# A change to a kernel

A Trainium2 kernel in raw Bass for eight cores. Each change is traced through the code before it is run; then its result is given, and at the end why.

## The inputs

The reference program's inputs, by name, type and shape, before any split over the cores:

~~~text
x: float32 [16, 512, 256]
adj: float32 [16, 512, 512]
nodemask: float32 [16, 512]
L0_gnn_Wq_w: float32 [256, 256]
L0_gnn_Wq_b: float32 [256]
L0_gnn_Wk_w: float32 [256, 256]
L0_gnn_Wk_b: float32 [256]
L0_gnn_Wv_w: float32 [256, 256]
L0_gnn_Wv_b: float32 [256]
L1_gnn_Wqk: float32 [256, 512]
L1_gnn_Wv: float32 [256, 256]
~~~

## The kernel

This version passes the check below.

~~~python
from contextlib import ExitStack
import numpy as np
import concourse.bass as bass
from concourse import mybir
F32 = mybir.dt.float32
F32R = mybir.dt.float32r
ALU = mybir.AluOpType
ACT = mybir.ActivationFunctionType
AX_X = mybir.AxisListType.X
CORES = 8
P = 128
LN_EPS = 1e-5
DMA = 16
class Graph:
    def __init__(self, number):
        self.number = number
    def count(self, per, k):
        return self.number * per + k
def graph_layers_kernel(nc, x, adj, adjT, nodemask, wq_cols, wk, wvT, bv, wqkT, wv1, out):
    B, N, D = x.shape
    T = N // P
    KD = D // P
    VC = D + 2
    C_BK = KD * (D + 1)
    C_MASK = C_BK + KD
    INV_SCALE = 1.0 / float(D) ** 0.5
    WARM_UPS = 19
    assert T == 4 and KD == 2 and B == 2 and wq_cols.shape[1] == C_MASK + B * T
    x_rows = x.rearrange("b (t p) d -> b p t d", p=P)
    adj_rows = adj.rearrange("b (t p) j -> b p t j", p=P)
    adjT_rows = adjT.rearrange("b (t p) i -> b p t i", p=P)
    out_rows = out.rearrange("b (t p) d -> b p t d", p=P)
    first, second = Graph(0), Graph(1)
    with ExitStack() as ctx:
        def sb(name, shape, dt=F32):
            return ctx.enter_context(nc.sbuf_tensor(name, shape, dt))
        def sem(name):
            return ctx.enter_context(nc.semaphore(name))
        def f32(t):
            return t.bitcast(F32)
        ps = ctx.enter_context(nc.psum_tensor("ps", [P, 8, 512], F32))
        BANK_WARM, BANK_BIAS, BANK_BQBK, BANK_M0, BANK_M1 = 5, 4, 0, 6, 1
        BANK_TR = 0
        BANK_SPROJ = (2, 6)
        BANK_S2PROJ = (6, 2)
        BANK_V = (4, 5, 6, 7)
        BANK_S = (2, 3, 4, 5)
        BANK_PV = (0, 1, 2, 3)
        BANK_S2 = ((4, 5, 6, 7), (5, 6, 0, 2))
        BANK_V2 = ((4, 1, 3, 2), (5, 6, 4, 0))
        BANK_SMALL = 7
        m1_psum_rows = ps[:, BANK_M1, :].rearrange("p (k d) -> p k d", k=KD)
        def small(n, col, width):
            at = n.number * 256 + col
            return ps[:, BANK_SMALL, at:at + width]
        MAX_COL, SUM_COL = P, P + 8
        def score_bank(t):
            return ps[:, BANK_S[t]]
        def v2_tile(n, t):
            return ps[:, BANK_V2[n.number][t], 0:D]
        ident, ones, neg_half = sb("ident", [P, P]), sb("ones", [P, P]), sb("neg_half", [P, T])
        wk_sb, wq_sb = sb("wk_sb", [P, KD * D]), sb("wq_sb", [P, C_MASK + B * T])
        wk_rows = wk_sb[:].rearrange("p (k d) -> p k d", k=KD)
        wq_bq = wq_sb[:, 0:C_BK].rearrange("p (k d) -> p k d", k=KD)
        bk_col, mask_col = wq_sb[:, C_BK:C_MASK], wq_sb[:, C_MASK:C_MASK + B * T]
        mask_scaled = sb("mask_scaled", [P, B, T])
        bqbk_1, bqbk_col = sb("bqbk_1", [P, 1]), sb("bqbk_col", [P, 1])
        wvT_sb, wqkT_sb, wv1_sb = sb("wvT_sb", [P, KD, D]), sb("wqkT_sb", [P, 2 * KD, D]), sb("wv1_sb", [P, KD, D])
        bv_all = sb("bv_all", [P, D])
        M0h, M0l = sb("M0h", [P, KD, D], F32R), sb("M0l", [P, KD, D], F32R)
        wqkh, wqkl = sb("wqkh", [P, 2 * KD, D], F32R), sb("wqkl", [P, 2 * KD, D], F32R)
        M1h, M1l = sb("M1h", [P, KD, D], F32R), sb("M1l", [P, KD, D], F32R)
        Wvh, Wvl = sb("Wvh", [P, KD, VC], F32R), sb("Wvl", [P, KD, VC], F32R)
        W1h, W1l = sb("W1h", [P, KD, D], F32R), sb("W1l", [P, KD, D], F32R)
        sbias, bqbk = sb("sbias", [P, KD]), sb("bqbk", [P, 1])
        x_in = [sb(f"x_in{i}", [P, T, D]) for i in range(B)]
        adjT_in = [sb(f"adjT_in{i}", [P, T, N]) for i in range(B)]
        adj_in = [sb(f"adj_in{i}", [P, T, N]) for i in range(B)]
        mask_all = [sb(f"mask_all{i}", [P, N]) for i in range(B)]
        x1 = [sb(f"x1_{i}", [P, T, D]) for i in range(B)]
        hT = [(sb(f"hTh{i}", [P, KD, N], F32R), sb(f"hTl{i}", [P, KD, N], F32R)) for i in range(B)]
        h2T = [(sb("h2Th0", [P, KD, N], F32R), sb("h2Tl0", [P, KD, N], F32R)), hT[0]]
        soft = [sb(f"soft{i}", [P, T]) for i in range(B)]
        xn, xn2 = sb("xn", [P, T, D]), sb("xn2", [P, T, D])
        sTh, sTl = sb("sTh", [P, KD, N], F32R), sb("sTl", [P, KD, N], F32R)
        s2Th, s2Tl = sb("s2Th", [P, KD, N], F32R), sb("s2Tl", [P, KD, N], F32R)
        vh, vl = sb("vh", [P, T, VC], F32R), sb("vl", [P, T, D], F32R)
        e_row = sb("e_row", [P, T])
        Ph, Pl = sb("Ph", [P, T, N], F32R), sb("Pl", [P, T, N], F32R)
        row_inv = sb("row_inv", [P, T])
        st1, st2 = sb("st1", [P, T, 6]), sb("st2", [P, T, 6])
        mom1, mom2 = sb("mom1", [P, 4, T]), sb("mom2", [P, 4, T])
        ve1, ve2 = sb("ve1", [P, T]), sb("ve2", [P, T])
        rstd1, rstd2 = sb("rstd1", [P, T]), sb("rstd2", [P, T])
        mean1 = sb("mean1", [P, T])
        nmr1, nmr2 = sb("nmr1", [P, T]), sb("nmr2", [P, T])
        w_products = sb("w_products", [P, T, N])
        w_log = [sb(f"w_log{i}", [P, T]) for i in range(B)]
        max4, neg_max4, neg_max = sb("max4", [T, 1]), sb("neg_max4", [T, P]), sb("neg_max", [P, 1])
        w_exp, w_sum, w_inv = sb("w_exp", [P, T]), sb("w_sum", [P, 1]), sb("w_inv", [P, 1])
        sv = sb("sv", [P, T, D])
        x_landed = [[sem(f"x_landed0{part}") for part in "ab"], [sem("x_landed1")]]
        adjT_landed = [sem(f"adjT_landed{i}") for i in range(B)]
        adj_landed = [sem(f"adj_landed{i}") for i in range(B)]
        mask_landed = [sem(f"mask_landed{i}") for i in range(B)]
        w0_landed, wqk_landed = sem("w0_landed"), sem("wqk_landed")
        wv_landed, wv1_landed, bv_landed = sem("wv_landed"), sem("wv1_landed"), sem("bv_landed")
        ones_ready, const_ready, v_ones = sem("ones_ready"), sem("const_ready"), sem("v_ones")
        mask_ready, bqbk_ready = sem("mask_ready"), sem("bqbk_ready")
        m0_psum, m0h_ready, m0_ready = sem("m0_psum"), sem("m0h_ready"), sem("m0_ready")
        wvh_ready, wvcol_ready, wv_ready = sem("wvh_ready"), sem("wvcol_ready"), sem("wv_ready")
        bias_psum, bias_ready = sem("bias_psum"), sem("bias_ready")
        wqkh_ready, wqkl_ready = sem("wqkh_ready"), sem("wqkl_ready")
        m1_psum, m1h_ready, m1_ready = sem("m1_psum"), sem("m1h_ready"), sem("m1_ready")
        w1h_ready, w1_ready = sem("w1h_ready"), sem("w1_ready")
        stats1, moments1, var1 = sem("stats1"), sem("moments1"), sem("var1")
        var1_half, rstd1_half = sem("var1_half"), sem("rstd1_half")
        rstd1_ready, nmr1_ready, mean1_ready = sem("rstd1_ready"), sem("nmr1_ready"), sem("mean1_ready")
        xn_by_dve, xn_by_act, xbv_ready = sem("xn_by_dve"), sem("xn_by_act"), sem("xbv_ready")
        hT_psum, hTh_ready, hTl_ready = sem("hT_psum"), sem("hTh_ready"), sem("hTl_ready")
        sT_psum, sTh_ready, sTl_ready = sem("sT_psum"), sem("sTh_ready"), sem("sTl_ready")
        v_psum, vh_ready, vl_ready, e_ready = sem("v_psum"), sem("vh_ready"), sem("vl_ready"), sem("e_ready")
        s_psum, exp_ready, p_ready = sem("s_psum"), sem("exp_ready"), sem("p_ready")
        ph_ready, pl_ready = sem("ph_ready"), sem("pl_ready")
        pv_psum, inv_ready, x1_ready = sem("pv_psum"), sem("inv_ready"), sem("x1_ready")
        stats2, moments2, var2 = sem("stats2"), sem("moments2"), sem("var2")
        rstd2_ready, nmr2_ready = sem("rstd2_ready"), sem("nmr2_ready")
        xn2_by_dve, xn2_by_act = sem("xn2_by_dve"), sem("xn2_by_act")
        h2T_psum, h2Th_ready, h2Tl_ready = sem("h2T_psum"), sem("h2Th_ready"), sem("h2Tl_ready")
        s2T_psum, s2Th_ready, s2Tl_ready = sem("s2T_psum"), sem("s2Th_ready"), sem("s2Tl_ready")
        adjm_ready, s2_psum, w_ready = sem("adjm_ready"), sem("s2_psum"), sem("w_ready")
        wlogT_psum = sem("wlogT_psum")
        max4_ready, negmax4_ready = sem("max4_ready"), sem("negmax4_ready")
        max_psum, negmax_ready, wexp_ready = sem("max_psum"), sem("negmax_ready"), sem("wexp_ready")
        sum_psum, winv_ready, soft_ready = sem("sum_psum"), sem("winv_ready"), sem("soft_ready")
        v2_psum, sv_ready = [sem(f"v2_psum{i}") for i in range(B)], sem("sv_ready")
        y_by_pool, y_by_dve, stored = sem("y_by_pool"), sem("y_by_dve"), sem("stored")
        X_PARTS, HALVES, TILES1 = (slice(0, 2), slice(2, 4)), (1, 0), (2, 3, 0, 1)
        DVE_XN1 = T - 1
        ACT_XN2 = T // 2
        block = ctx.enter_context(nc.Block())
        @block.sync
        def _(sp):
            sp.dma_start(x_in[0][:, X_PARTS[1]], x_rows[0][:, X_PARTS[1]]).then_inc(x_landed[0][1], DMA)
            sp.wait_ge(const_ready, 3)
            sp.dma_start(wq_sb[:], wq_cols).then_inc(w0_landed, DMA)
            sp.wait_ge(x_landed[0][1], DMA)
            sp.dma_start(wvT_sb[:], wvT.rearrange("(k p) d -> p k d", p=P)).then_inc(wv_landed, DMA)
            sp.dma_start(x_in[1][:], x_rows[1]).then_inc(x_landed[1][0], DMA)
            sp.dma_start(wqkT_sb[:], wqkT.rearrange("(k p) d -> p k d", p=P)).then_inc(wqk_landed, DMA)
            sp.dma_start(bv_all[:], bv.rearrange("(a d) -> a d", a=1).to_broadcast([P, D])).then_inc(bv_landed, DMA)
            sp.dma_start(adjT_in[0][:], adjT_rows[0]).then_inc(adjT_landed[0], DMA)
            for i in range(B):
                if i > 0:
                    sp.dma_start(wv1_sb[:], wv1.rearrange("(k p) d -> p k d", p=P)).then_inc(wv1_landed, DMA)
                    sp.dma_start(adjT_in[i][:], adjT_rows[i]).then_inc(adjT_landed[i], DMA)
                sp.dma_start(mask_all[i][:], nodemask[i:i + 1, :].to_broadcast([P, N])).then_inc(mask_landed[i], DMA)
                sp.dma_start(adj_in[i][:], adj_rows[i]).then_inc(adj_landed[i], DMA)
            stores = 0
            def store(n, tiles):
                sp.dma_start(out_rows[n.number, :, tiles], x1[n.number][:, tiles]).then_inc(stored, DMA)
                return stores + 1
            for tiles in slice(0, 2), slice(2, 3), slice(3, 4):
                sp.wait_ge(y_by_pool, tiles.stop)
                stores = store(first, tiles)
            for tiles in slice(0, 2), slice(2, 3), slice(3, 4):
                sp.wait_ge(y_by_dve, tiles.stop)
                stores = store(second, tiles)
            sp.wait_ge(stored, stores * DMA)
        @block.gpsimd
        def _(pool):
            def power(ve, rstd, var_sem, var_done, rstd_sem):
                pool.wait_ge(var_sem, var_done)
                nc.gpsimd.tensor_tensor(rstd[:], ve[:], neg_half[:], ALU.pow).then_inc(rstd_sem, 1)
            def power_half(half, tiles):
                pool.wait_ge(var1_half, half + 1)
                nc.gpsimd.tensor_tensor(rstd1[:, tiles], ve1[:, tiles], neg_half[:, tiles], ALU.pow).then_inc(rstd1_half, 1)
            def add_value_bias(n):
                nc.gpsimd.tensor_tensor(x_in[n.number][:], x_in[n.number][:],
                                        bv_all[:].rearrange("p (o d) -> p o d", o=1).to_broadcast([P, T, D]),
                                        ALU.add).then_inc(xbv_ready, 1)
            def mask_adjacency(n):
                pool.wait_ge(adj_landed[n.number], DMA)
                pool.wait_ge(mask_landed[n.number], DMA)
                for t in range(T):
                    adj_t = adj_in[n.number][:, t]
                    nc.gpsimd.tensor_tensor(adj_t, adj_t, mask_all[n.number][:], ALU.mult).then_inc(adjm_ready, 1)
            def add_residual(n, t):
                pool.wait_ge(sv_ready, t + 1)
                x1_t = x1[n.number][:, t]
                nc.gpsimd.tensor_tensor(x1_t, sv[:, t], x1_t, ALU.add).then_inc(y_by_pool, 1)
            nc.gpsimd.memset(ones[:], 1.0).then_inc(ones_ready, 1)
            nc.gpsimd.memset(ident[:], 0.0).then_inc(const_ready, 1)
            nc.gpsimd.memset(neg_half[:], -0.5).then_inc(const_ready, 1)
            pool.wait_ge(const_ready, 2)
            nc.gpsimd.affine_select(out=ident[:], in_=ident[:], compare_op=ALU.not_equal, fill=1.0, base=0,
                                    pattern=[[-1, P]], channel_multiplier=1).then_inc(const_ready, 1)
            for half, part in enumerate(HALVES):
                power_half(half, X_PARTS[part])
            power(ve1, rstd1, var1, 1, rstd1_ready)
            pool.wait_ge(bv_landed, DMA)
            pool.wait_ge(xn_by_dve, DVE_XN1)
            pool.wait_ge(xn_by_act, T - DVE_XN1)
            pool.wait_ge(wqkl_ready, 1)
            add_value_bias(first)
            pool.wait_ge(xn_by_act, T - DVE_XN1 + T)
            add_value_bias(second)
            power(ve2, rstd2, var2, 1, rstd2_ready)
            pool.wait_ge(xn2_by_dve, T - ACT_XN2)
            mask_adjacency(first)
            mask_adjacency(second)
            power(ve2, rstd2, var2, 2, rstd2_ready)
            for t in range(T):
                add_residual(first, t)
        @block.scalar
        def _(act):
            def normalise1(n, t):
                act.wait_ge(nmr1_ready, n.count(1, 1))
                nc.scalar.activation(xn[:, t], x_in[n.number][:, t], ACT.Identity, bias=nmr1[:, t:t + 1],
                                     scale=rstd1[:, t:t + 1]).then_inc(xn_by_act, 1)
            def normalise2(n):
                act.wait_ge(nmr2_ready, n.count(1, 1))
                for t in range(ACT_XN2):
                    nc.scalar.activation(xn2[:, t], x1[n.number][:, t], ACT.Identity, bias=nmr2[:, t:t + 1],
                                         scale=rstd2[:, t:t + 1]).then_inc(xn2_by_act, 1)
            def hT_high(n, k):
                act.wait_ge(hT_psum, n.count(KD, k + 1))
                nc.scalar.activation(hT[n.number][0][:, k], ps[:, BANK_TR + k], ACT.Relu).then_inc(hTh_ready, 1)
            def sT_high(n, k):
                act.wait_ge(sT_psum, n.count(KD, k + 1))
                nc.scalar.activation(sTh[:, k], ps[:, BANK_SPROJ[n.number] + k], ACT.Identity, bias=sbias[:, k:k + 1]
                                     ).then_inc(sTh_ready, 1)
            def v_high(n, pair):
                act.wait_ge(v_psum, n.count(T, 2 * pair + 2))
                tiles, banks = slice(2 * pair, 2 * pair + 2), slice(BANK_V[2 * pair], BANK_V[2 * pair] + 2)
                nc.scalar.activation(vh[:, tiles, 0:D], ps[:, banks, 0:D], ACT.Identity).then_inc(vh_ready, 1)
            def exp_scores(n, t):
                act.wait_ge(s_psum, n.count(T, t + 1))
                act.wait_ge(e_ready, n.count(2, t // 2 + 1))
                nc.scalar.activation(score_bank(t), score_bank(t), ACT.Exp, bias=e_row[:, t:t + 1]).then_inc(exp_ready, 1)
            def P_high(n, t):
                act.wait_ge(p_ready, n.count(T, t + 1))
                nc.scalar.activation(Ph[:, t], score_bank(t), ACT.Identity).then_inc(ph_ready, 1)
            def h2T_high(n, k):
                act.wait_ge(h2T_psum, n.count(KD, k + 1))
                nc.scalar.activation(h2T[n.number][0][:, k], ps[:, BANK_TR + k], ACT.Relu).then_inc(h2Th_ready, 1)
            def s2T_high(n, k):
                act.wait_ge(s2T_psum, n.count(KD, k + 1))
                nc.scalar.activation(s2Th[:, k], ps[:, BANK_S2PROJ[n.number] + k], ACT.Identity).then_inc(s2Th_ready, 1)
            def exp_w(n):
                act.wait_ge(negmax_ready, n.count(1, 1))
                nc.scalar.activation(w_exp[:], w_log[n.number][:], ACT.Exp, bias=neg_max[:], accum_out=w_sum[:]
                                     ).then_inc(wexp_ready, 1)
            def softmax(n):
                act.wait_ge(winv_ready, n.count(1, 1))
                nc.scalar.activation(soft[n.number][:], w_exp[:], ACT.Copy, scale=w_inv[:]).then_inc(soft_ready, 1)
            def softmax_v(n, t):
                act.wait_ge(soft_ready, n.count(1, 1))
                act.wait_ge(v2_psum[n.number], t + 1)
                nc.scalar.activation(sv[:, t], v2_tile(n, t), ACT.Copy, scale=soft[n.number][:, t:t + 1]
                                     ).then_inc(sv_ready, 1)
            nc.scalar.dma_start(x_in[0][:, X_PARTS[0]], x_rows[0][:, X_PARTS[0]]).then_inc(x_landed[0][0], DMA)
            act.wait_ge(const_ready, 3)
            nc.scalar.dma_start(wk_sb[:], wk).then_inc(w0_landed, DMA)
            normalise1(first, TILES1[3])
            act.wait_ge(m0_psum, 1)
            nc.scalar.activation(M0h[:], ps[:, BANK_M0:BANK_M0 + KD, 0:D], ACT.Identity).then_inc(m0h_ready, 1)
            hT_high(first, 0)
            hT_high(first, 1)
            act.wait_ge(wv_landed, DMA)
            nc.scalar.activation(Wvh[:, :, 0:D], wvT_sb[:], ACT.Identity).then_inc(wvh_ready, 1)
            act.wait_ge(bias_ready, 1)
            sT_high(first, 0)
            sT_high(first, 1)
            act.wait_ge(wqk_landed, DMA)
            nc.scalar.activation(wqkh[:], wqkT_sb[:], ACT.Identity).then_inc(wqkh_ready, 1)
            normalise1(second, 0)
            v_high(first, 0)
            normalise1(second, 1)
            v_high(first, 1)
            normalise1(second, 2)
            normalise1(second, 3)
            exp_scores(first, 0)
            exp_scores(first, 1)
            P_high(first, 0)
            hT_high(second, 0)
            hT_high(second, 1)
            P_high(first, 1)
            exp_scores(first, 2)
            exp_scores(first, 3)
            P_high(first, 2)
            P_high(first, 3)
            act.wait_ge(m1_psum, 1)
            nc.scalar.activation(M1h[:], m1_psum_rows, ACT.Identity).then_inc(m1h_ready, 1)
            sT_high(second, 0)
            sT_high(second, 1)
            nc.scalar.activation(mask_scaled[:].rearrange("p b t -> p (b t)"), mask_col, ACT.Copy,
                                 scale=INV_SCALE).then_inc(mask_ready, 1)
            v_high(second, 0)
            v_high(second, 1)
            normalise2(first)
            exp_scores(second, 0)
            exp_scores(second, 1)
            P_high(second, 0)
            h2T_high(first, 0)
            h2T_high(first, 1)
            exp_scores(second, 2)
            P_high(second, 1)
            exp_scores(second, 3)
            P_high(second, 2)
            P_high(second, 3)
            s2T_high(first, 0)
            s2T_high(first, 1)
            normalise2(second)
            h2T_high(second, 0)
            h2T_high(second, 1)
            s2T_high(second, 0)
            s2T_high(second, 1)
            exp_w(first)
            softmax(first)
            for t in range(T - 1):
                softmax_v(first, t)
            exp_w(second)
            softmax_v(first, T - 1)
            softmax(second)
        @block.vector
        def _(dve):
            def stats(n, t):
                nc.vector.bn_stats(st1[:, t], x_in[n.number][:, t]).then_inc(stats1, 1)
            def variance(st, mom, ve, stats_sem, stats_done, mom_sem, mom_done, var_sem):
                dve.wait_ge(stats_sem, stats_done)
                nc.vector.tensor_tensor(mom[:, 0], st[:, :, 1], st[:, :, 4], ALU.add).then_inc(mom_sem, 1)
                nc.vector.tensor_tensor(mom[:, 1], st[:, :, 1], st[:, :, 4], ALU.subtract).then_inc(mom_sem, 1)
                nc.vector.scalar_tensor_tensor(out=mom[:, 2], in0=st[:, :, 2], scalar=D * LN_EPS, in1=st[:, :, 5],
                                               op0=ALU.add, op1=ALU.add).then_inc(mom_sem, 1)
                dve.wait_ge(mom_sem, mom_done + 2)
                nc.vector.scalar_tensor_tensor(out=mom[:, 3], in0=mom[:, 1], scalar=0.25, in1=mom[:, 1],
                                               op0=ALU.mult, op1=ALU.mult).then_inc(mom_sem, 1)
                dve.wait_ge(mom_sem, mom_done + 4)
                nc.vector.scalar_tensor_tensor(out=ve, in0=mom[:, 2], scalar=1.0 / D, in1=mom[:, 3],
                                               op0=ALU.mult, op1=ALU.add).then_inc(var_sem, 1)
            def variance1_half(half, tiles):
                variance(st1[:, tiles], mom1[:, :, tiles], ve1[:, tiles], stats1, 2 * half + 2, moments1, 4 * half, var1_half)
            def variance1_second():
                variance(st1[:], mom1[:], ve1[:], stats1, 2 * T, moments1, 8, var1)
            def variance2(n):
                variance(st2[:], mom2[:], ve2[:], stats2, n.count(T, T), moments2, 4 * n.number, var2)
            def neg_mean_rstd(mom, rstd, nmr, rstd_sem, rstd_done, nmr_sem):
                dve.wait_ge(rstd_sem, rstd_done)
                nc.vector.scalar_tensor_tensor(out=nmr[:], in0=mom[:, 0], scalar=-0.5, in1=rstd[:],
                                               op0=ALU.mult, op1=ALU.mult).then_inc(nmr_sem, 1)
            def normalise2(n):
                dve.wait_ge(nmr2_ready, n.count(1, 1))
                for t in range(ACT_XN2, T):
                    nc.vector.tensor_scalar(xn2[:, t], x1[n.number][:, t], rstd2[:, t:t + 1], nmr2[:, t:t + 1],
                                            ALU.mult, ALU.add).then_inc(xn2_by_dve, 1)
            def relu_low(high, low, k, high_sem, low_sem, n):
                dve.wait_ge(high_sem, n.count(KD, k + 1))
                nc.vector.scalar_tensor_tensor(out=low[:, k], in0=ps[:, BANK_TR + k], scalar=0.0, in1=f32(high[:, k]),
                                               op0=ALU.max, op1=ALU.subtract).then_inc(low_sem, 1)
            def hT_low(n, k):
                relu_low(*hT[n.number], k, hTh_ready, hTl_ready, n)
            def h2T_low(n, k):
                relu_low(*h2T[n.number], k, h2Th_ready, h2Tl_ready, n)
            def sT_low(n, k):
                dve.wait_ge(sTh_ready, n.count(KD, k + 1))
                nc.vector.scalar_tensor_tensor(out=sTl[:, k], in0=ps[:, BANK_SPROJ[n.number] + k], scalar=sbias[:, k:k + 1],
                                               in1=f32(sTh[:, k]), op0=ALU.add, op1=ALU.subtract
                                               ).then_inc(sTl_ready, 1)
            def s2T_low(n, k):
                dve.wait_ge(s2Th_ready, n.count(KD, k + 1))
                nc.vector.tensor_tensor(s2Tl[:, k], ps[:, BANK_S2PROJ[n.number] + k], f32(s2Th[:, k]), ALU.subtract
                                        ).then_inc(s2Tl_ready, 1)
            def v_low(n, pair):
                tiles, banks = slice(2 * pair, 2 * pair + 2), slice(BANK_V[2 * pair], BANK_V[2 * pair] + 2)
                dve.wait_ge(vh_ready, n.count(2, pair + 1))
                nc.vector.tensor_tensor(vl[:, tiles], ps[:, banks, 0:D], f32(vh[:, tiles, 0:D]), ALU.subtract
                                        ).then_inc(vl_ready, 1)
                nc.vector.tensor_scalar(e_row[:, tiles], ps[:, banks, D], bqbk[:], None, ALU.add).then_inc(e_ready, 1)
            def weigh(n, t):
                dve.wait_ge(exp_ready, n.count(T, t + 1))
                if t == 0:
                    dve.wait_ge(adjT_landed[n.number], DMA)
                nc.vector.tensor_tensor(score_bank(t), score_bank(t), adjT_in[n.number][:, t], ALU.mult).then_inc(p_ready, 1)
            def P_low(n, t):
                dve.wait_ge(ph_ready, n.count(T, t + 1))
                nc.vector.tensor_tensor(Pl[:, t], score_bank(t), f32(Ph[:, t]), ALU.subtract).then_inc(pl_ready, 1)
            def residual(n, t):
                bank = BANK_PV[t]
                dve.wait_ge(pv_psum, n.count(T, t + 1))
                nc.vector.reciprocal(row_inv[:, t:t + 1], ps[:, bank, D:D + 1]).then_inc(inv_ready, 1)
                dve.wait_ge(inv_ready, n.count(T, t + 1))
                dve.wait_ge(xbv_ready, n.count(1, 1))
                nc.vector.scalar_tensor_tensor(out=x1[n.number][:, t], in0=ps[:, bank, 0:D],
                                               scalar=row_inv[:, t:t + 1], in1=x_in[n.number][:, t],
                                               op0=ALU.mult, op1=ALU.add).then_inc(x1_ready, 1)
                dve.wait_ge(x1_ready, n.count(T, t + 1))
                nc.vector.bn_stats(st2[:, t], x1[n.number][:, t]).then_inc(stats2, 1)
            def row_score(n, t):
                dve.wait_ge(s2_psum, n.count(T, t + 1))
                dve.wait_ge(adjm_ready, n.count(T, t + 1))
                dve.wait_ge(mask_ready, 1)
                nc.vector.tensor_tensor_reduce(out=w_products[:, t], in0=ps[:, BANK_S2[n.number][t]],
                                               in1=adj_in[n.number][:, t], scale=mask_scaled[:, n.number, t:t + 1], scalar=0.0,
                                               op0=ALU.mult, op1=ALU.add, accum_out=w_log[n.number][:, t:t + 1]
                                               ).then_inc(w_ready, 1)
            def tile_maxima(n):
                dve.wait_ge(wlogT_psum, n.count(1, 1))
                nc.vector.tensor_reduce(max4[:], small(n, 0, P)[0:T], AX_X, ALU.max).then_inc(max4_ready, 1)
                dve.wait_ge(max4_ready, n.count(1, 1))
                nc.vector.tensor_scalar(neg_max4[:], small(n, 0, P)[0:T], max4[:], -1.0, ALU.max, ALU.mult
                                        ).then_inc(negmax4_ready, 1)
            def maximum(n):
                dve.wait_ge(max_psum, n.count(1, 1))
                nc.vector.tensor_reduce(neg_max[:], small(n, MAX_COL, T), AX_X, ALU.min).then_inc(negmax_ready, 1)
            def inverse_sum(n):
                dve.wait_ge(sum_psum, n.count(1, 1))
                nc.vector.reciprocal(w_inv[:], small(n, SUM_COL, 1)).then_inc(winv_ready, 1)
            nc.vector.memset(Wvl[:, :, D:VC].bitcast(F32), 0.0)
            nc.vector.memset(Wvh[:, :, D:VC].bitcast(F32), 0.0)
            nc.vector.memset(vh[:, :, D + 1:VC].bitcast(F32), 0.0)
            nc.vector.memset(vh[:, :, D:D + 1].bitcast(F32), 1.0).then_inc(v_ones, 1)
            def normalise_first(t):
                nc.vector.tensor_scalar(xn[:, t], x_in[0][:, t], mean1[:, t:t + 1], rstd1[:, t:t + 1],
                                        ALU.subtract, ALU.mult).then_inc(xn_by_dve, 1)
            for half, part in enumerate(HALVES):
                tiles = X_PARTS[part]
                dve.wait_ge(x_landed[0][part], DMA)
                for t in range(tiles.start, tiles.stop):
                    stats(first, t)
                variance1_half(half, tiles)
                nc.vector.tensor_scalar(mean1[:, tiles], mom1[:, 0, tiles], 0.5, None, ALU.mult).then_inc(mean1_ready, 1)
            dve.wait_ge(rstd1_half, 1)
            dve.wait_ge(mean1_ready, 2)
            normalise_first(TILES1[0])
            normalise_first(TILES1[1])
            dve.wait_ge(rstd1_half, 2)
            nc.vector.scalar_tensor_tensor(out=nmr1[:, TILES1[3]:TILES1[3] + 1], in0=mom1[:, 0, TILES1[3]:TILES1[3] + 1],
                                           scalar=-0.5, in1=rstd1[:, TILES1[3]:TILES1[3] + 1],
                                           op0=ALU.mult, op1=ALU.mult).then_inc(nmr1_ready, 1)
            normalise_first(TILES1[2])
            dve.wait_ge(m0h_ready, 1)
            nc.vector.tensor_tensor(M0l[:], ps[:, BANK_M0:BANK_M0 + KD, 0:D], f32(M0h[:]), ALU.subtract
                                    ).then_inc(m0_ready, 1)
            hT_low(first, 0)
            hT_low(first, 1)
            dve.wait_ge(w0_landed, 2 * DMA)
            nc.vector.tensor_tensor(bqbk_1[:], bk_col[:, 1:2], wq_bq[:, 1, D:D + 1], ALU.mult).then_inc(bqbk_ready, 1)
            dve.wait_ge(m0_psum, 1)
            nc.vector.tensor_copy(Wvh[:, :, D], ps[:, BANK_M0:BANK_M0 + KD, D]).then_inc(wvcol_ready, 1)
            dve.wait_ge(bqbk_ready, 1)
            nc.vector.scalar_tensor_tensor(out=bqbk_col[:], in0=wq_bq[:, 0, D:D + 1], scalar=bk_col[:, 0:1],
                                           in1=bqbk_1[:], op0=ALU.mult, op1=ALU.add).then_inc(bqbk_ready, 1)
            dve.wait_ge(wvcol_ready, 1)
            nc.vector.tensor_tensor(Wvl[:, :, D], ps[:, BANK_M0:BANK_M0 + KD, D], f32(Wvh[:, :, D]), ALU.subtract
                                    ).then_inc(wv_ready, 1)
            dve.wait_ge(bias_psum, 1)
            nc.vector.tensor_copy(sbias[:], ps[:, BANK_BIAS, 0:KD]).then_inc(bias_ready, 1)
            dve.wait_ge(wvh_ready, 1)
            nc.vector.tensor_tensor(Wvl[:, :, 0:D], wvT_sb[:], f32(Wvh[:, :, 0:D]), ALU.subtract).then_inc(wv_ready, 1)
            dve.wait_ge(x_landed[1][0], DMA)
            stats(second, 0)
            stats(second, 1)
            stats(second, 2)
            stats(second, 3)
            dve.wait_ge(bias_psum, 2)
            nc.vector.tensor_copy(bqbk[:], ps[:, BANK_BQBK, 0:1]).then_inc(bias_ready, 1)
            variance1_second()
            sT_low(first, 0)
            neg_mean_rstd(mom1, rstd1, nmr1, rstd1_ready, 1, nmr1_ready)
            sT_low(first, 1)
            dve.wait_ge(wqkh_ready, 1)
            nc.vector.tensor_tensor(wqkl[:], wqkT_sb[:], f32(wqkh[:]), ALU.subtract).then_inc(wqkl_ready, 1)
            v_low(first, 0)
            v_low(first, 1)
            weigh(first, 0)
            weigh(first, 1)
            P_low(first, 0)
            hT_low(second, 0)
            hT_low(second, 1)
            P_low(first, 1)
            weigh(first, 2)
            weigh(first, 3)
            P_low(first, 2)
            P_low(first, 3)
            dve.wait_ge(m1h_ready, 1)
            nc.vector.tensor_tensor(M1l[:], m1_psum_rows, f32(M1h[:]), ALU.subtract).then_inc(m1_ready, 1)
            sT_low(second, 0)
            sT_low(second, 1)
            for t in range(T):
                residual(first, t)
            variance2(first)
            dve.wait_ge(wv1_landed, DMA)
            nc.vector.tensor_copy(W1h[:], wv1_sb[:]).then_inc(w1h_ready, 1)
            v_low(second, 0)
            neg_mean_rstd(mom2, rstd2, nmr2, rstd2_ready, 1, nmr2_ready)
            normalise2(first)
            v_low(second, 1)
            weigh(second, 0)
            weigh(second, 1)
            P_low(second, 0)
            h2T_low(first, 0)
            h2T_low(first, 1)
            weigh(second, 2)
            P_low(second, 1)
            weigh(second, 3)
            P_low(second, 2)
            P_low(second, 3)
            s2T_low(first, 0)
            s2T_low(first, 1)
            for t in range(T):
                residual(second, t)
            variance2(second)
            dve.wait_ge(w1h_ready, 1)
            nc.vector.tensor_tensor(W1l[:], wv1_sb[:], f32(W1h[:]), ALU.subtract).then_inc(w1_ready, 1)
            row_score(first, 0)
            neg_mean_rstd(mom2, rstd2, nmr2, rstd2_ready, 2, nmr2_ready)
            normalise2(second)
            row_score(first, 1)
            row_score(first, 2)
            row_score(first, 3)
            h2T_low(second, 0)
            h2T_low(second, 1)
            tile_maxima(first)
            s2T_low(second, 0)
            maximum(first)
            s2T_low(second, 1)
            inverse_sum(first)
            for t in range(T):
                row_score(second, t)
            tile_maxima(second)
            maximum(second)
            inverse_sum(second)
            dve.wait_ge(soft_ready, second.count(1, 1))
            for t in range(T):
                dve.wait_ge(v2_psum[second.number], t + 1)
                x1_t = x1[second.number][:, t]
                nc.vector.scalar_tensor_tensor(out=x1_t, in0=v2_tile(second, t), scalar=soft[second.number][:, t:t + 1],
                                               in1=x1_t, op0=ALU.mult, op1=ALU.add).then_inc(y_by_dve, 1)
        @block.tensor
        def _(pe):
            HIGH, LOW = 0, 1
            def accumulate(out_ap, pairs, begins=True, ends=True):
                for i, (stationary, moving) in enumerate(pairs):
                    mm = nc.tensor.matmul(out_ap, stationary, moving, start=begins and i == 0,
                                          stop=ends and i == len(pairs) - 1)
                return mm
            def transposed(src, done):
                for k in range(KD):
                    for t in range(T):
                        mm = nc.tensor.transpose(ps[:, BANK_TR + k, t * P:(t + 1) * P], src[:, t, k * P:(k + 1) * P],
                                                 ident[:])
                    mm.then_inc(done, 1)
            def transpose_first_h():
                for i, t in enumerate(TILES1):
                    if i < DVE_XN1:
                        pe.wait_ge(xn_by_dve, i + 1)
                    else:
                        pe.wait_ge(xn_by_act, i + 1 - DVE_XN1)
                    for k in range(KD):
                        mm = nc.tensor.transpose(ps[:, BANK_TR + k, t * P:(t + 1) * P], xn[:, t, k * P:(k + 1) * P],
                                                 ident[:])
                        if i == T - 1:
                            mm.then_inc(hT_psum, 1)
            def transpose_second_h():
                pe.wait_ge(xn_by_act, T - DVE_XN1 + T)
                transposed(xn, hT_psum)
            def transpose_h2(n):
                pe.wait_ge(xn2_by_act, n.count(ACT_XN2, ACT_XN2))
                pe.wait_ge(xn2_by_dve, n.count(T - ACT_XN2, T - ACT_XN2))
                transposed(xn2, h2T_psum)
            def project(n, weight, h, bank, high_sem, low_sem, done):
                (wh, wl), (hh, hl) = weight, h
                def high(k, q, **ends):
                    cols = slice(k * P, (k + 1) * P)
                    accumulate(ps[:, bank + k], [(wh[:, q, cols], hh[:, q]), (wl[:, q, cols], hh[:, q])],
                               begins=q == 0, ends=False)
                def low(k):
                    cols = slice(k * P, (k + 1) * P)
                    accumulate(ps[:, bank + k], [(wh[:, q, cols], hl[:, q]) for q in range(KD)], begins=False
                               ).then_inc(done, 1)
                pe.wait_ge(high_sem, n.count(KD, 1))
                for k in range(KD):
                    high(k, 0)
                pe.wait_ge(high_sem, n.count(KD, 2))
                for k in range(KD):
                    high(k, 1)
                pe.wait_ge(low_sem, n.count(KD, 2))
                for k in range(KD):
                    low(k)
            def values(n, t):
                rows_t = slice(t * P, (t + 1) * P)
                hh, hl = hT[n.number]
                accumulate(ps[:, BANK_V[t], 0:VC],
                           [pair for q in range(KD) for pair in ((hh[:, q, rows_t], Wvh[:, q]),
                                                                 (hh[:, q, rows_t], Wvl[:, q]),
                                                                 (hl[:, q, rows_t], Wvh[:, q]))]).then_inc(v_psum, 1)
            def scores(n, t):
                if t == 0:
                    pe.wait_ge(sTl_ready, n.count(KD, KD))
                if t == 2:
                    pe.wait_ge(e_ready, n.count(2, 1))
                rows_t = slice(t * P, (t + 1) * P)
                hh, hl = hT[n.number]
                accumulate(ps[:, BANK_S[t]],
                           [pair for q in range(KD) for pair in ((sTh[:, q, rows_t], hh[:, q]),
                                                                 (sTh[:, q, rows_t], hl[:, q]),
                                                                 (sTl[:, q, rows_t], hh[:, q]))]).then_inc(s_psum, 1)
            def weighted_values(n, t):
                rows_t = slice(t * P, (t + 1) * P)
                bank = ps[:, BANK_PV[t], 0:VC]
                if t == 0:
                    pe.wait_ge(vl_ready, n.count(2, 2))
                for j in range(T):
                    if t == 0:
                        pe.wait_ge(ph_ready, n.count(T, j + 1))
                    accumulate(bank, [(Ph[:, j, rows_t], vh[:, j])], begins=j == 0, ends=False)
                    accumulate(bank[:, 0:D], [(Ph[:, j, rows_t], vl[:, j])], begins=False, ends=False)
                for j in range(T):
                    if t == 0:
                        pe.wait_ge(pl_ready, n.count(T, j + 1))
                    mm = accumulate(bank, [(Pl[:, j, rows_t], vh[:, j])], begins=False, ends=j == T - 1)
                mm.then_inc(pv_psum, 1)
            def scores2(n, tiles):
                hh, hl = h2T[n.number]
                waits = tiles[0] == 0
                for q in range(KD):
                    if waits:
                        pe.wait_ge(s2Th_ready, n.count(KD, q + 1))
                    for t in tiles:
                        rows_t = slice(t * P, (t + 1) * P)
                        accumulate(ps[:, BANK_S2[n.number][t]], [(hh[:, q, rows_t], s2Th[:, q]), (hl[:, q, rows_t], s2Th[:, q])],
                                   begins=q == 0, ends=False)
                    if waits:
                        pe.wait_ge(s2Tl_ready, n.count(KD, q + 1))
                    for t in tiles:
                        rows_t = slice(t * P, (t + 1) * P)
                        mm = accumulate(ps[:, BANK_S2[n.number][t]], [(hh[:, q, rows_t], s2Tl[:, q])],
                                        begins=False, ends=q == KD - 1)
                        if q == KD - 1:
                            mm.then_inc(s2_psum, 1)
            def values2(n, t):
                rows_t = slice(t * P, (t + 1) * P)
                hh, hl = h2T[n.number]
                accumulate(v2_tile(n, t),
                           [pair for q in range(KD) for pair in ((hh[:, q, rows_t], W1h[:, q]),
                                                                 (hh[:, q, rows_t], W1l[:, q]),
                                                                 (hl[:, q, rows_t], W1h[:, q]))]).then_inc(v2_psum[n.number], 1)
            def values2_beside(n, t, between):
                rows_t = slice(t * P, (t + 1) * P)
                hh, hl = h2T[n.number]
                for q in range(KD):
                    mm = accumulate(v2_tile(n, t), [(hh[:, q, rows_t], W1h[:, q]), (hh[:, q, rows_t], W1l[:, q]),
                                                    (hl[:, q, rows_t], W1h[:, q])], begins=q == 0, ends=q == KD - 1)
                    if q == 0:
                        between()
                mm.then_inc(v2_psum[n.number], 1)
            def log_weights_transposed(n):
                pe.wait_ge(w_ready, n.count(T, T))
                nc.tensor.transpose(small(n, 0, P)[0:T], w_log[n.number][:], ident[:]).then_inc(wlogT_psum, 1)
            def maxima_to_all(n):
                pe.wait_ge(negmax4_ready, n.count(1, 1))
                nc.tensor.transpose(small(n, MAX_COL, T), neg_max4[:], ident[0:T, 0:T]).then_inc(max_psum, 1)
            def sum_to_all(n):
                pe.wait_ge(wexp_ready, n.count(1, 1))
                nc.tensor.matmul(small(n, SUM_COL, 1), ones[:], w_sum[:], start=True, stop=True).then_inc(sum_psum, 1)
            def warm_up(times):
                for _ in range(times):
                    nc.tensor.matmul(ps[:, BANK_WARM, 0:P], ones[:], ones[:], start=True, stop=True)
            pe.wait_ge(ones_ready, 1)
            warm_up(WARM_UPS)
            pe.wait_ge(w0_landed, 2 * DMA)
            for k in range(KD):
                mm = accumulate(ps[:, BANK_M0 + k, 0:D + 1],
                                [(wk_rows[:, q, k * P:(k + 1) * P], wq_bq[:, q]) for q in range(KD)])
            mm.then_inc(m0_psum, 1)
            pe.wait_ge(const_ready, 3)
            transpose_first_h()
            def score_bias():
                for k in range(KD):
                    mm = accumulate(ps[:, BANK_BIAS, k:k + 1],
                                    [(wq_bq[:, q, k * P:(k + 1) * P], bk_col[:, q:q + 1]) for q in range(KD)])
                mm.then_inc(bias_psum, 1)
            def project_s(n):
                project(n, (M0h, M0l), hT[n.number], BANK_SPROJ[n.number], hTh_ready, hTl_ready, sT_psum)
            def project_s2(n):
                project(n, (M1h, M1l), h2T[n.number], BANK_S2PROJ[n.number], h2Th_ready, h2Tl_ready, s2T_psum)
            score_bias()
            pe.wait_ge(m0_ready, 1)
            project_s(first)
            pe.wait_ge(bqbk_ready, 2)
            nc.tensor.matmul(ps[:, BANK_BQBK, 0:1], ones[:], bqbk_col[:], start=True, stop=True
                             ).then_inc(bias_psum, 1)
            pe.wait_ge(wv_ready, 2)
            pe.wait_ge(bias_ready, 1)
            values(first, 0)
            values(first, 1)
            values(first, 2)
            values(first, 3)
            scores(first, 0)
            scores(first, 1)
            pe.wait_ge(bias_ready, 2)
            transpose_second_h()
            scores(first, 2)
            scores(first, 3)
            pe.wait_ge(e_ready, 2)
            project_s(second)
            pe.wait_ge(wqkl_ready, 1)
            for k in range(KD):
                cols = slice(k * P, (k + 1) * P)
                mm = accumulate(m1_psum_rows[:, k],
                                [pair for q in range(KD) for pair in ((wqkh[:, KD + q, cols], wqkh[:, q]),
                                                                      (wqkh[:, KD + q, cols], wqkl[:, q]),
                                                                      (wqkl[:, KD + q, cols], wqkh[:, q]))])
            mm.then_inc(m1_psum, 1)
            pe.wait_ge(v_ones, 1)
            weighted_values(first, 0)
            pe.wait_ge(m1_ready, 1)
            for t in range(1, T):
                weighted_values(first, t)
            pe.wait_ge(sTl_ready, second.count(KD, KD))
            for t in range(T):
                values(second, t)
            pe.wait_ge(x1_ready, first.count(T, T))
            scores(second, 0)
            scores(second, 1)
            transpose_h2(first)
            scores(second, 2)
            scores(second, 3)
            pe.wait_ge(e_ready, second.count(2, 2))
            project_s2(first)
            for t in range(T):
                weighted_values(second, t)
            for t in range(T):
                scores2(first, (t,))
            transpose_h2(second)
            pe.wait_ge(w1_ready, 1)
            pe.wait_ge(w_ready, first.count(T, 1))
            values2(first, 0)
            log_weights_transposed(first)
            project_s2(second)
            maxima_to_all(first)
            scores2(second, (0, 1))
            sum_to_all(first)
            scores2(second, (2,))
            scores2(second, (3,))
            values2(first, 1)
            values2_beside(first, 2, lambda: log_weights_transposed(second))
            values2(first, 3)
            maxima_to_all(second)
            values2(second, 0)
            sum_to_all(second)
            values2(second, 1)
            pe.wait_ge(sv_ready, 1)
            values2(second, 2)
            values2(second, 3)
def kernel(x, adj, nodemask, L0_gnn_Wq_w, L0_gnn_Wq_b, L0_gnn_Wk_w, L0_gnn_Wk_b, L0_gnn_Wv_w, L0_gnn_Wv_b,
           L1_gnn_Wqk, L1_gnn_Wv):
    import concourse.bacc as bacc
    from concourse.bass_utils import run_bass_kernel_spmd
    def by_partition(a):
        return np.swapaxes(np.reshape(a, (-1, P, a.shape[-1])), 0, 1)
    graphs = x.shape[0] // CORES
    wq_bq = np.concatenate([by_partition(L0_gnn_Wq_w), by_partition(L0_gnn_Wq_b[:, None])], axis=2)
    bk = by_partition(L0_gnn_Wk_b[:, None])
    shared = {
        "wk": np.reshape(by_partition(L0_gnn_Wk_w), (P, -1)), "wvT": np.transpose(L0_gnn_Wv_w), "bv": L0_gnn_Wv_b,
        "wqkT": np.transpose(L1_gnn_Wqk), "wv1": L1_gnn_Wv,
    }
    in_maps = []
    for c in range(CORES):
        mine = slice(c * graphs, (c + 1) * graphs)
        mask = by_partition(np.reshape(nodemask[mine], (-1, 1)))
        wq_cols = np.concatenate([np.reshape(a, (P, -1)) for a in (wq_bq, bk, mask)], axis=1)
        own = {"x": x[mine], "adj": adj[mine], "adjT": np.transpose(adj[mine], (0, 2, 1)), "nodemask": nodemask[mine],
               "wq_cols": wq_cols}
        in_maps.append({name: np.ascontiguousarray(a) for name, a in {**own, **shared}.items()})
    nc = bacc.Bacc("TRN2", target_bir_lowering=False, num_devices=1)
    ins = [nc.dram_tensor(name, a.shape, F32, kind="ExternalInput").ap() for name, a in in_maps[0].items()]
    out = nc.dram_tensor("out", in_maps[0]["x"].shape, F32, kind="ExternalOutput").ap()
    graph_layers_kernel(nc, *ins, out)
    result = run_bass_kernel_spmd(nc, in_maps, core_ids=list(range(CORES)))
    return np.concatenate([r["out"] for r in result.results], axis=0)
~~~

## The check

Each version is built for the chip and then run in the instruction-level simulator with its race detector on. The run must end, and the outputs must be finite and agree with the reference within bounds. A version can fail by a data race, a semaphore race, a deadlock, NaN or inf, wrong values, a read of memory that it has not written, or a refusal by the build. The simulator fills memory that was never written with NaN and refuses most reads of bytes that still belong to an earlier tile.

## Change 1, to the kernel above

~~~diff
--- before.py
+++ after.py
@@ -45,7 +45,7 @@
         BANK_S2PROJ = (6, 2)
         BANK_V = (4, 5, 6, 7)
         BANK_S = (2, 3, 4, 5)
-        BANK_PV = (0, 1, 2, 3)
+        BANK_PV = (0, 2, 3, 1)
         BANK_S2 = ((4, 5, 6, 7), (5, 6, 0, 2))
         BANK_V2 = ((4, 1, 3, 2), (5, 6, 4, 0))
         BANK_SMALL = 7
@@ -569,7 +569,7 @@
                 pe.wait_ge(xn2_by_act, n.count(ACT_XN2, ACT_XN2))
                 pe.wait_ge(xn2_by_dve, n.count(T - ACT_XN2, T - ACT_XN2))
                 transposed(xn2, h2T_psum)
-            def project(n, weight, h, bank, high_sem, low_sem, done):
+            def project(n, weight, h, bank, high_sem, low_sem, done, by_block):
                 (wh, wl), (hh, hl) = weight, h
                 def high(k, q, **ends):
                     cols = slice(k * P, (k + 1) * P)
@@ -579,6 +579,15 @@
                     cols = slice(k * P, (k + 1) * P)
                     accumulate(ps[:, bank + k], [(wh[:, q, cols], hl[:, q]) for q in range(KD)], begins=False
                                ).then_inc(done, 1)
+                if by_block:
+                    pe.wait_ge(high_sem, n.count(KD, 2))
+                    for k in range(KD):
+                        high(k, 0)
+                        high(k, 1)
+                        if k == 0:
+                            pe.wait_ge(low_sem, n.count(KD, 2))
+                        low(k)
+                    return
                 pe.wait_ge(high_sem, n.count(KD, 1))
                 for k in range(KD):
                     high(k, 0)
@@ -596,31 +605,50 @@
                                                                  (hh[:, q, rows_t], Wvl[:, q]),
                                                                  (hl[:, q, rows_t], Wvh[:, q]))]).then_inc(v_psum, 1)
             def scores(n, t):
+                rows_t = slice(t * P, (t + 1) * P)
+                hh, hl = hT[n.number]
                 if t == 0:
+                    pe.wait_ge(sTh_ready, n.count(KD, KD))
+                    accumulate(ps[:, BANK_S[t]], [(sTh[:, q, rows_t], h[:, q]) for q in range(KD) for h in (hh, hl)],
+                               ends=False)
                     pe.wait_ge(sTl_ready, n.count(KD, KD))
+                    accumulate(ps[:, BANK_S[t]], [(sTl[:, q, rows_t], hh[:, q]) for q in range(KD)], begins=False
+                               ).then_inc(s_psum, 1)
+                    return
                 if t == 2:
                     pe.wait_ge(e_ready, n.count(2, 1))
-                rows_t = slice(t * P, (t + 1) * P)
-                hh, hl = hT[n.number]
                 accumulate(ps[:, BANK_S[t]],
                            [pair for q in range(KD) for pair in ((sTh[:, q, rows_t], hh[:, q]),
                                                                  (sTh[:, q, rows_t], hl[:, q]),
                                                                  (sTl[:, q, rows_t], hh[:, q]))]).then_inc(s_psum, 1)
-            def weighted_values(n, t):
+            def high_rows(n, t):
                 rows_t = slice(t * P, (t + 1) * P)
                 bank = ps[:, BANK_PV[t], 0:VC]
-                if t == 0:
-                    pe.wait_ge(vl_ready, n.count(2, 2))
                 for j in range(T):
                     if t == 0:
                         pe.wait_ge(ph_ready, n.count(T, j + 1))
                     accumulate(bank, [(Ph[:, j, rows_t], vh[:, j])], begins=j == 0, ends=False)
                     accumulate(bank[:, 0:D], [(Ph[:, j, rows_t], vl[:, j])], begins=False, ends=False)
+            def low_rows(n, t):
+                rows_t = slice(t * P, (t + 1) * P)
+                bank = ps[:, BANK_PV[t], 0:VC]
                 for j in range(T):
                     if t == 0:
                         pe.wait_ge(pl_ready, n.count(T, j + 1))
                     mm = accumulate(bank, [(Pl[:, j, rows_t], vh[:, j])], begins=False, ends=j == T - 1)
                 mm.then_inc(pv_psum, 1)
+            def weighted_values(n, last_bank_sem):
+                pe.wait_ge(vl_ready, n.count(2, 2))
+                high_rows(n, 0)
+                pe.wait_ge(pl_ready, n.count(T, 1))
+                high_rows(n, 1)
+                low_rows(n, 0)
+                low_rows(n, 1)
+                high_rows(n, 2)
+                low_rows(n, 2)
+                pe.wait_ge(last_bank_sem, 1)
+                high_rows(n, 3)
+                low_rows(n, 3)
             def scores2(n, tiles):
                 hh, hl = h2T[n.number]
                 waits = tiles[0] == 0
@@ -682,9 +710,11 @@
                                     [(wq_bq[:, q, k * P:(k + 1) * P], bk_col[:, q:q + 1]) for q in range(KD)])
                 mm.then_inc(bias_psum, 1)
             def project_s(n):
-                project(n, (M0h, M0l), hT[n.number], BANK_SPROJ[n.number], hTh_ready, hTl_ready, sT_psum)
+                project(n, (M0h, M0l), hT[n.number], BANK_SPROJ[n.number], hTh_ready, hTl_ready, sT_psum,
+                        n is second)
             def project_s2(n):
-                project(n, (M1h, M1l), h2T[n.number], BANK_S2PROJ[n.number], h2Th_ready, h2Tl_ready, s2T_psum)
+                project(n, (M1h, M1l), h2T[n.number], BANK_S2PROJ[n.number], h2Th_ready, h2Tl_ready, s2T_psum,
+                        True)
             score_bias()
             pe.wait_ge(m0_ready, 1)
             project_s(first)
@@ -714,13 +744,12 @@
                                                                       (wqkl[:, KD + q, cols], wqkh[:, q]))])
             mm.then_inc(m1_psum, 1)
             pe.wait_ge(v_ones, 1)
-            weighted_values(first, 0)
-            pe.wait_ge(m1_ready, 1)
-            for t in range(1, T):
-                weighted_values(first, t)
+            weighted_values(first, m1_ready)
+            values(second, 0)
+            values(second, 1)
             pe.wait_ge(sTl_ready, second.count(KD, KD))
-            for t in range(T):
-                values(second, t)
+            values(second, 2)
+            values(second, 3)
             pe.wait_ge(x1_ready, first.count(T, T))
             scores(second, 0)
             scores(second, 1)
@@ -729,8 +758,7 @@
             scores(second, 3)
             pe.wait_ge(e_ready, second.count(2, 2))
             project_s2(first)
-            for t in range(T):
-                weighted_values(second, t)
+            weighted_values(second, m1_ready)
             for t in range(T):
                 scores2(first, (t,))
             transpose_h2(second)
~~~

### Trace

1. Inventory, in diff order.
 - `BANK_PV` goes from (0, 1, 2, 3) to (0, 2, 3, 1). It sets the banks of the weighted values and of `residual`.
 - `project` gains `by_block`. That path waits for both high halves, then finishes block k = 0 before block k = 1. It touches `high_sem`, `low_sem`, `done` and banks `bank + k`.
 - `scores(n, 0)` is split. It waits for `sTh_ready`, issues the sTh products, waits for `sTl_ready`, then issues the sTl products. Bank `BANK_S[0]` = 2.
 - `weighted_values` becomes `high_rows`, `low_rows` and a driver that waits for `pl_ready` and `last_bank_sem`.
 - `project_s` passes `n is second`; `project_s2` passes True.
 - In the main stream, `weighted_values(first, m1_ready)` replaces four calls, and `values(second, 0)` and `values(second, 1)` move ahead of the `sTl_ready` wait.
 - `weighted_values(second, m1_ready)` replaces a loop.

2. The new PV banks, first graph. `high_rows(0)` begins in bank 0. Its earlier contents were the bqbk product and then the second graph's transposes. `bias_ready` 2 is waited for before the transposes, and `project_s(second)` waits for `hTl_ready` 4, so both readers are finished.
 Is bank 2 free for `high_rows(1)`? It held scores tile 0. Its last readers are `P_high(first, 0)`, covered by `ph_ready` 1..4 in `high_rows(0)`, and `P_low(first, 0)`, covered by `pe.wait_ge(pl_ready, n.count(T, 1))` = 1. Closed.
 Bank 3 (t = 2) held scores tile 1. `low_rows(0)` has waited for `pl_ready` up to 4. Bank 1 (t = 3) held M1, whose readers end at `m1_ready` 1, waited for just before `high_rows(n, 3)`.

3. Accumulation in step 2's banks. Tiles 0 and 1 are open together, but in banks 0 and 2. By the Trainium skill's PSUM page, `first_mm` clears only its own bank, so neither group loses its bits. `pv_psum` rises in the order t = 0, 1, 2, 3, matching `residual(first, t)`, which waits for t + 1 and reads `BANK_PV[t]`.

4. `project` by block, second graph: banks 6 and 7. `high_sem` is 4, and `low_sem` is 4 before `low(0)`. The k = 0 group is closed with `sT_psum` 3, then k = 1 gives 4. ACT may read bank 6 while PE writes bank 7, which are different banks. `e_ready` 2 precedes, so v tiles 2 and 3 have left banks 6 and 7. `sTh[:, 0]` is rewritten only after `sT_psum` 3, issued after `scores(first, 3)`, and matmuls complete in order. The first graph's call takes the old path.

5. Split `scores(first, 0)`. The new lines are `pe.wait_ge(sTh_ready, n.count(KD, KD))` = 2, then `accumulate(ps[:, BANK_S[t]], ...)` with `begins` True. The first matmul overwrites all 512 columns of bank 2.
 What does bank 2 hold? `BANK_SPROJ = (2, 6)`, so `project_s(first)` placed its k = 0 result in bank 2 and its k = 1 result in bank 3. Two readers use bank 2:
 - `sT_high(first, 0)` on ACT, which increments `sTh_ready`;
 - `sT_low(first, 0)` on DVE, `in0=ps[:, BANK_SPROJ[n.number] + k]`, which increments `sTl_ready`.
 The new wait covers the ACT reader only. `sTh_ready` 2 says nothing about the DVE reader, which itself starts only after `sTh_ready` 1.

6. Does some other PE wait order `sT_low(first, 0)` before that matmul? PE waits since `project_s(first)` are `bqbk_ready` 2, `wv_ready` 2 and `bias_ready` 1. In DVE order the last of these is produced by the Wvl subtraction (`wv_ready` 2). After it come `stats(second, 0..3)`, the bqbk copy, `variance1_second()` and only then `sT_low(first, 0)`. `values(first, 0..3)` adds no wait. `bias_ready` 2 comes after `scores(first, 1)` and is itself incremented before `sT_low`. The `sTl_ready` 2 wait stands after the four sTh matmuls into bank 2.
 No edge exists in the other direction either: `sT_low(first, 0)` does not wait for `s_psum`. The write and the read of bank 2 are therefore unordered. The Trainium skill's PSUM page also makes TensorE writing and VectorE reading one bank and quadrant at once a collision. If the write comes first, sTl is computed from scores, not from the projection.

7. The same split for the second graph: `BANK_SPROJ[1]` is 6, while scores tile 0 uses bank 2. `residual(first, 1)` was bank 2's last reader, covered by `x1_ready` 4. By then `sTl_ready` 4 has also been waited for in the main stream. No fault there. `scores(first, 1)` into bank 3 follows `sTl_ready` 2 and is sound.

8. Moved `values(second, 0)` and `values(second, 1)`: banks 4 and 5, formerly scores tiles 2 and 3. `pl_ready` 4 was reached in `low_rows`, so they are free. Tiles 2 and 3 use banks 6 and 7 and stay behind `sTl_ready` 4. `v_high(second, 0)` rewrites vh at `v_psum` 6, behind all weighted values of the first graph in PE order.

9. `weighted_values(second, m1_ready)`: `m1_ready` is already 1, so it gives no new protection. Bank 1 held the h2T transposes of the first graph, whose readers are covered by `h2Tl_ready` 2 in `project_s2(first)`. Banks 2 and 3 are covered by `pl_ready` 5 and 8. Bank 0 is also covered by `h2Tl_ready` 2. `transpose_h2(second)` into banks 0 and 1 waits for xn2, which follows every `residual(second, t)`.

10. Could the new waits form a cycle? `pl_ready` 4 needs P_high and P_low of the first graph, which need from PE only work already issued. `m1_ready` needs M1h and M1l, whose matmuls precede `weighted_values`. No cycle is found. `project_s2` by block writes banks 6, 7 and then 2, 3: `e_ready` 6 frees the first pair, and the second graph's residuals free the other.

11. Weighing. The bank rotation, block order, moved values and new semaphore counts all hold. One fault remains: in `scores(first, 0)` the sTh products start in bank 2 behind `sTh_ready` alone, while `sT_low(first, 0)` may still have to read that bank. The missing order exists on every schedule, since no semaphore joins the two. DVE has stats and variance work queued before that read. Wrong sTl values would be a consequence; the forecast is that the race detector reports bank 2 first.

Verdict before the run: it fails with a data race (chance of passing: 3 in 100).

### Result

The version failed with a data race.

~~~text
PsumBankConflict: PSUM bank conflict (core 0): DVE READ(ps) and the earlier PE WRITE(ps) both use PSUM bank 2, partitions 0-31, and nothing orders them: the earlier instruction is PE instruction #76 and engine DVE is only synchronized with PE instructions through #48.
Prior Instruction I-643 :  PE Matmult out=[dt.float32@ps_set+1024:[[4096, 128], [1, 512]]] in=[dt.float32r@hTl0_set+512:[[1024, 128], [1, 512]], dt.float32r@sTh_set+512:[[1024, 128], [1, 128]]] start_tensor_calc=False stop_tensor_calc=False tile_size=(128, 128) tile_position=(0, 0) 
Current Instruction I-329 : DVE TensorScalarPtr wait:S[sTh_ready]>=1 out=[dt.float32r@sTl_set:[[1024, 128], [1, 512]]] in=[dt.float32@ps_set+1024:[[4096, 128], [1, 512]], dt.float32@sbias_set:[[2, 128], [1, 1]], dt.float32@sTh_set:[[1024, 128], [1, 512]]] op0=AluOpType.add reverse0=False op1=AluOpType.subtract reverse1=False apply_transpose=False is_tensor_scalar_addr=False is_scalar_tensor_tensor=True is_tensor_tensor_scan=False negate_second_output=False  update:S[sTl_ready]++1
~~~

## Trying a fix

Step 5 of the trace found this fault: `PE instruction #76`, a matmul reading `sTh` and `hTl0`, writes bank 2 for `scores(first, 0)`, unordered with `sT_low(first, 0)`, the DVE read there. PE needs `sTl_ready` 1 first; waiting for 2 would undo the split.

~~~diff
--- before.py
+++ after.py
@@ -610,4 +610,5 @@
                 if t == 0:
                     pe.wait_ge(sTh_ready, n.count(KD, KD))
+                    pe.wait_ge(sTl_ready, n.count(KD, 1))
                     accumulate(ps[:, BANK_S[t]], [(sTh[:, q, rows_t], h[:, q]) for q in range(KD) for h in (hh, hl)],
                                ends=False)
~~~

`sTl_ready` 1 is raised by the only DVE reader of the projection in bank 2, so the first sTh product now follows it. Bank 3 stays behind count 2. DVE raises count 1 from work that needs only earlier PE products, so no cycle arises, and count 2 follows count 1 on the same engine. For the second graph the count is 3, already passed. The rotated banks and block order were recounted without another fault; a hidden one is the remaining risk. Chance of passing: 94 in 100.

The patched version passed the check.

The pass confirms that the patched version has no race or deadlock that the simulator sees; it was not run on a chip. The patch cures the fault with the least order. It gives up the overlap of the sTh products with `sT_low(first, 0)`; that with `sT_low(first, 1)` stays. For the second graph the split gains nothing, as PE has already waited for `sTl_ready` 4. No run tested the other hunks alone.

## Why change 1 failed

Before the change, the wait for `sTl_ready` 2 stood ahead of the first score product, so both the ACT reader and the DVE reader of bank 2 had finished. The deciding rule is the message's bank rule. The Trainium skill's PSUM page agrees and makes a TensorE write beside a VectorE read of one bank and quadrant a hardware error. On a chip, sTl could also be computed from scores.

The trace in hindsight. The forecast before the first run was right. Steps 5 and 6 decided it.

Step 10 is false in "`e_ready` 6 frees the first pair": the wait before `project_s2(first)` is `second.count(2, 2)` = 4, and only four increments exist. Its conclusion that banks 6 and 7 are free still holds with 4.

The pass of the patched version shows, in the simulator, no fault in the bank rotation, the moved values or the block order taken together. The trace named no second fault.

To carry over. When a wait is split or moved so that matmuls start earlier, list every earlier access by another engine to the destination PSUM bank, here including the engine computing the low part, and check that a wait, direct or through other engines, orders each before the first write.
